# A change to a kernel

A Trainium2 kernel in Tile for eight cores. Each change is traced through the code before it is run; then its result is given, and at the end why.

## The inputs

From the reference program:

~~~python
kernel_name = 'mk_adj_ffn_d1_adj_256_b664ec'
~~~

The reference program's inputs, by name, type and shape, before any split over the cores:

~~~text
x: bfloat16 [3327, 256]
adj: bfloat16 [3327, 3327]
L0_gnn_W: bfloat16 [256, 256]
L0_gnn_We: bfloat16 [8, 1]
L0_gnn_be: bfloat16 [8]
L0_gnn_a_src: bfloat16 [8, 32]
L0_gnn_a_dst: bfloat16 [8, 32]
L0_gnn_Wr: bfloat16 [256, 256]
L0_gnn_br: bfloat16 [256]
L0_ffn_ln1_w: bfloat16 [256]
L0_ffn_ln2_w: bfloat16 [256]
L0_ffn_wq: bfloat16 [256, 256]
L0_ffn_wk: bfloat16 [128, 256]
L0_ffn_wv: bfloat16 [128, 256]
L0_ffn_wo: bfloat16 [256, 256]
L0_ffn_router_w: bfloat16 [8, 256]
L0_ffn_w1: bfloat16 [8, 682, 256]
L0_ffn_w2: bfloat16 [8, 256, 682]
L0_ffn_w3: bfloat16 [8, 682, 256]
~~~

## The kernel

This version passes the check below. Parts that the changes do not touch are left out, as marked.

~~~python
import numpy as np
from concourse import mybir, bass
import concourse.tile as tile
F32, F16, BF16 = mybir.dt.float32, mybir.dt.float16, mybir.dt.bfloat16
U16, U32 = mybir.dt.uint16, mybir.dt.uint32
ALU = mybir.AluOpType
ACT = mybir.ActivationFunctionType
AX = mybir.AxisListType
N, NPAD, M, P, T, C = 3327, 3328, 416, 104, 4, 256
KS = 6
K1 = KS + 1
NV = 24
HID = 682
NKT = 26
GROUPS = [list(range(8))]
HCH = [(j * 128, min(128, HID - j * 128)) for j in range(6)]
WPK = 2 * HID * 2 + 6 * C
def input_shard_spec():
    e = ("core_a", "core_b", "hbm")
    return {"L0_ffn_w1": (e, None, None), "L0_ffn_w2": (e, None, None), "L0_ffn_w3": (e, None, None)}
def _rope_const():
    inv = 1.0 / 10000.0 ** (np.arange(0, 64, 2, dtype=np.float32) / 64)
# ... lines 23 to 33 left out
    return out
def _mask_const():
    r = np.arange(8)[:, None, None]
    u = np.arange(16)[None, :, None]
    v = np.arange(16)[None, None, :]
    out = np.zeros((8, 128, 16), np.float32)
    for c in range(8):
        out[c] = np.where(8 * u + r <= 8 * v + c, 0.0, -1e30).reshape(128, 16)
    return out
def kernel(tc, ins, outs):
# ... lines 44 to 48 left out
    V, S, G, PE, SY = nc.vector, nc.scalar, nc.gpsimd, nc.tensor, nc.sync
# ... lines 50 to 66 left out
    with ExitStack() as st:
        pc = st.enter_context(tc.tile_pool(name="const", bufs=1))
        pd = st.enter_context(tc.tile_pool(name="dramp", bufs=1, space=bass.MemoryType.DRAM))
        def ct(name, shape, dt):
            return pc.tile(shape, dt, name=name)
        xt = ct("xt", [P, T, C], BF16)
# ... lines 73 to 76 left out
        wn = ct("n_L0_gnn_W", [128, 2, C], BF16)
        S.dma_start(out=wn[:], in_=ins["L0_gnn_W"][:, :].rearrange("(a p) c -> p a c", p=128))
        cp = ct("cp", [128, 128 + 128 + 2 * NV + 16], F32)
        S.dma_start(out=cp[:], in_=cpack_d[:, :])
        ident = cp[:, 0:128]
        ltri = cp[0:P, 128:256]
        iotav = cp[0:P, 256:256 + 2 * NV].rearrange("p (a v) -> p a v", a=2)
        hsel = cp[:, 256 + 2 * NV:].rearrange("p (a h) -> p a h", a=2)
        asd = ct("asd", [128, 2, 2], BF16)
        S.dma_start(out=asd[:, 0, :], in_=ins["L0_gnn_a_dst"][:, :].flatten().rearrange("(a p) -> p a", p=128))
        S.dma_start(out=asd[:, 1, :], in_=ins["L0_gnn_a_src"][:, :].flatten().rearrange("(a p) -> p a", p=128))
        idb = ct("idb", [128, 128], BF16)
        V.tensor_copy(idb[:], ident)
        S.preload_act_table_set("natural_log_exp_and_others")
        eps5 = ct("eps5", [128, 1], F32)
# ... lines 92 to 100 left out
        x1 = ct("x1", [P, T, C], F32)
# ... lines 102 to 118 left out
        with ExitStack() as sa:
            pa = sa.enter_context(tc.tile_pool(name="pa", bufs=1))
            pk = sa.enter_context(tc.tile_pool(name="pk", bufs=2))
            pp = sa.enter_context(tc.tile_pool(name="ppA", bufs=1, space=bass.MemoryType.PSUM))
            adv = adj[0:3320, :].rearrange("(m r) c -> r m c", r=8)
            adt = [pa.tile([P, NPAD], BF16, name="adt%d" % t, tag="adt", bufs=3) for t in range(T)]
            for t in range(T):
                V.memset(adt[t][:, N:NPAD], 0.0)
            def load_adj(t):
                if t < 3:
                    SY.dma_start(out=adt[t][:, 0:N], in_=adv[bass.ds(pid, 1), t * P:(t + 1) * P, :].rearrange("o p c -> (o p) c"))
                else:
                    SY.dma_start(out=adt[t][0:103, 0:N], in_=adv[bass.ds(pid, 1), 312:415, :].rearrange("o p c -> (o p) c"))
                    SY.dma_start(out=adt[t][103:104, 0:N], in_=adj[bass.ds(lastr, 1), :])
            dmask = pa.tile([P, 8 * P], BF16, name="dmask")
            SY.dma_start(out=dmask[:], in_=dmask_d[bass.ds(pid, 1), :, :].rearrange("o p j -> (o p) j"))
            load_adj(0)
            dgb = pa.tile([P, T], BF16, name="dgb")
# ... lines 137 to 147 left out
            load_adj(3)
            def load_w(name, rows):
                t = ct("n_" + name, [128, rows // 128, C], BF16)
                SY.dma_start(out=t[:], in_=ins[name][:, :].rearrange("(a p) c -> p a c", p=128))
                return t
# ... lines 153 to 182 left out
            keys = [pa.tile([P, NPAD], U32, name="key%d" % i) for i in range(2)]
            for i in range(2):
                kv16 = keys[i][:].bitcast(U16).rearrange("p (j two) -> p j two", two=2)
                G.iota(kv16[:, :, 0].rearrange("p (m r) -> p m r", r=8), pattern=[[1, M], [M, 8]], base=0, channel_multiplier=0,
                       allow_small_or_imprecise_dtypes=True)
            def transpose_to(dst_fn, src, nchunk, rows=128):
                for a in range(nchunk):
                    for ck in range(2):
                        ps = pp.tile([128, 128], BF16, name="ptr", tag="ptr", bufs=2)
                        PE.transpose(ps[:, 0:rows], src[0:rows, a, ck * 128:(ck + 1) * 128], idb[0:rows, 0:rows])
                        dst_fn(ps, ck, a)
            WT = pa.tile([128, 2, 256], BF16, name="WT")
            WrT = pa.tile([128, 2, 256], BF16, name="WrT")
            def perm_dst(dst):
                def f(ps, ck, a):
                    S.copy(dst[:, ck, :].rearrange("p (d h) -> p h d", h=8)[:, a * 4:(a + 1) * 4, :],
                           ps[:].rearrange("p (h d) -> p h d", d=32))
                return f
            def plain_dst(dst):
                def f(ps, ck, a):
                    S.copy(dst[:, ck, a * 128:(a + 1) * 128], ps[:])
                return f
            def dup_transpose(dst, rot, src, nch):
                nh = 2 * nch
                for ck in range(2):
                    ps = pp.tile([128, 2, 128], BF16, name="pdup", tag="ptr", bufs=2)
                    for a in range(nch):
                        PE.transpose(ps[:, a, :], src[:, a, ck * 128:(ck + 1) * 128], idb[:])
                    flat = ps[:, 0:nch, :].rearrange("p a f -> p (a f)")
                    S.copy(dst[:, ck, :, :, :], flat.rearrange("p (h d) -> p h d", h=nh).unsqueeze(2).to_broadcast([128, nh, 2, 64]))
                    pv = flat.rearrange("p (h two d) -> p h two d", two=2, d=32)
                    for hf in range(2):
                        (S.copy if hf else V.tensor_copy)(
                            rot[:, ck, :, :, hf * 32:hf * 32 + 32], pv[:, :, 1 - hf, :].unsqueeze(2).to_broadcast([128, nh, 2, 32]))
            transpose_to(perm_dst(WT), wn, 2)
            ablk = pa.tile([128, 2, 16], BF16, name="ablk")
            for a in range(2):
                for k in range(2):
                    V.tensor_scalar(ablk[:, a, k * 8:(k + 1) * 8], hsel[:, a, :], asd[:, k, a:a + 1], None, ALU.mult)
            wsd = pa.tile([128, 2, 16], F16, name="wsd")
            for ck in range(2):
                ps = pp.tile([128, 16], F32, name="pwsd", tag="ptr", bufs=2)
                for a in range(2):
                    PE.matmul(ps[:], lhsT=wn[:, a, ck * 128:(ck + 1) * 128], rhs=ablk[:, a, :], start=(a == 0), stop=(a == 1))
                V.tensor_copy(wsd[:, ck, :], ps[:])
            def rsqrt_act(dst, src, eps, tmp):
                S.activation(tmp, src, ACT.Ln, bias=eps)
                S.activation(dst, tmp, ACT.Exp, scale=-0.5)
            xnT = pa.tile([128, 2, 2, M], F16, name="xnT")
            htab = nc.dram_tensor("htab", [NPAD, 272], U16)
            hrow = pa.tile([P, T, 272], U16, name="hrow")
            pay = pa.tile([P, T, 3, 21], F32, name="pay")
            G.memset(pay[:, :, 1:3, 12:13], 0.0)
            Gts = [pa.tile([128, 2, K1, 272], U16, name="Gt%d" % i) for i in range(2)]
            for i in range(2):
                G.memset(Gts[i][96:128, :, KS, :], 0)
            mv = pa.tile([P, T, 2], F32, name="mv")
            rs = pa.tile([P, T], F32, name="rs")
            for t in range(T):
                bs = pk.tile([P, 6], F32, name="bs")
                V.bn_stats(bs[:], xt[:, t, :])
                V.bn_aggr(mv[:, t, :], bs[:])
            lt = pa.tile([P, T], F32, name="lt")
            rsqrt_act(rs[:], mv[:, :, 1], eps5[0:P, :], lt[:])
            for t in range(T):
                xn = pk.tile([P, C], F32, name="xn")
                V.tensor_scalar(xn[:], xt[:, t, :], mv[:, t, 0:1], rs[:, t:t + 1], ALU.subtract, ALU.mult)
                ps = pp.tile([128, 2, P], F32, name="pxn", tag="pxn")
                for ck in range(2):
                    PE.transpose(ps[:, ck, :], xn[:, ck * 128:(ck + 1) * 128], ident[0:P, 0:P])
                hi = xnT[:, 0, :, t * P:(t + 1) * P]
                S.copy(hi, ps[:])
                V.tensor_tensor(xnT[:, 1, :, t * P:(t + 1) * P], ps[:], hi, ALU.subtract)
            def xn_matmul(ps, rhs, t, start, stop):
                for i, (hl, ck) in enumerate(((0, 0), (0, 1), (1, 0), (1, 1))):
                    PE.matmul(ps, lhsT=xnT[:, hl, ck, t * P:(t + 1) * P], rhs=rhs[:, ck, :], start=start and i == 0, stop=stop and i == 3)
            for t in range(T):
                ph = pp.tile([P, 272], F32, name="ph", tag="ph")
                xn_matmul(ph[:, 0:256], WT, t, True, True)
                xn_matmul(ph[:, 256:272], wsd, t, True, True)
                S.copy(hrow[:, t, 0:256].bitcast(F16), ph[:, 0:256])
                S.copy(Gts[t // 2][0:P, t % 2, KS, 0:256].bitcast(F16), ph[:, 0:256])
                V.tensor_copy(hrow[:, t, 256:272].bitcast(F32), ph[:, 256:264])
                G.tensor_copy(Gts[t // 2][0:P, t % 2, KS, 256:272], hrow[:, t, 256:272])
                V.tensor_tensor(pay[:, t, :, 13:21], ph[:, 264:272].unsqueeze(1).to_broadcast([P, 3, 8]),
                                beb[0:P, :].unsqueeze(1).to_broadcast([P, 3, 8]), ALU.add)
            with tc.collective(replica_groups=GROUPS, shared_outs=[htab[:, :]], sems=1) as cc:
                inc = cc.remote_dma_broadcast_einops(
                    htab[:, :].rearrange("(r t p) c -> p r t c", r=8, t=T), hrow[:], remote_sem=cc.sems[0],
                    repeat="R p t c -> S p R t c")
                cc.wait_inc(cc.sems[0], inc, acquire=[htab[:, :]])
            G.memset(vaug[:].bitcast(U32), 0x3C003C00)
            sel = pa.tile([P, T, 3, 128], F32, name="sel")
            G.memset(sel[:, :, 1:3, 0:P], 0.0)
            G.memset(sel[:, :, 0, P:128], 0.0)
            G.tensor_copy(sel[:, :, 0, 0:P], ident[0:P, 0:P].unsqueeze(1).to_broadcast([P, T, P]))
            NSEG = 8
            SEG = NPAD // NSEG
            B3 = [128, K1, 8]
            selT = pa.tile([128, T, 3, P], F32, name="selT")
            zb = pa.tile([128, T, K1, 8], F32, name="zb")
            nov = pa.tile([P, T, 2], F32, name="nov")
            def weights_a():
                transpose_to(perm_dst(WrT), wrn, 2)
                dup_transpose(wqT, wqR, wqn, 2)
                dup_transpose(wkT, wkR, wkn, 1)
            def weights_b():
                transpose_to(plain_dst(wvT), wvn, 1)
                transpose_to(plain_dst(woT), won, 2)
                for ck in range(2):
                    ps = pp.tile([128, 8], BF16, name="prw", tag="ptr", bufs=2)
                    PE.transpose(ps[:], rwn[:, ck * 128:(ck + 1) * 128], idb[0:8, 0:8])
                    V.tensor_copy(rwT[:, ck, :], ps[:])
                brp = pa.tile([1, 256], BF16, name="brp")
                V.tensor_copy(brp[:].rearrange("p (d h) -> p h d", h=8), brn[:].rearrange("p (h d) -> p h d", d=32))
                brp_[0] = brp
            def expert_in(wi, w, pp):
                dst = wpk[:, wi * 2 * HID:(wi + 1) * 2 * HID].rearrange("p (k f) -> p k f", k=2)
                for ck in range(2):
                    for jj in range(0, 6, 3):
                        ps = pp.tile([128, 3, 128], BF16, name="pwt", tag="pv", bufs=2)
                        tot = 0
                        for j in range(jj, jj + 3):
                            o, n = HCH[j]
                            PE.transpose(ps[:, j - jj, 0:n], w[0:n, j, ck * 128:(ck + 1) * 128], idb[0:n, 0:n])
                            tot += n
                        S.copy(dst[:, ck, jj * 128:jj * 128 + tot], ps[:].rearrange("p a b -> p (a b)")[:, 0:tot])
            def weights_c(pp):
                dst = wpk[:, 4 * HID:].rearrange("p (j c) -> p j c", c=C)
                for j in range(6):
                    o, n = HCH[j]
                    ps = pp.tile([128, 256], BF16, name="pw2", tag="pv", bufs=2)
                    for a in range(2):
                        PE.transpose(ps[0:n, a * 128:(a + 1) * 128], w2[:, a, o:o + n], idb[:])
                    S.copy(dst[0:n, j, :], ps[0:n, :])
            brp_ = [None]
            G.memset(wpk[:, 2 * HID * 2:], 0.0)
            for t in range(T):
                key = keys[t % 2]
                win = adt[t][:, 8 * P * t:8 * P * (t + 1)]
                (V if t < 2 else G).tensor_tensor(win, win, dmask[:], ALU.mult)
                S.copy(key[:].bitcast(BF16).rearrange("p (j two) -> p j two", two=2)[:, :, 1], adt[t][:])
                cand = pk.tile([P, NSEG * 8], F32, name="cand")
                kf = key[:].bitcast(F32)
                for s in range(NSEG):
                    V.max(cand[:, s * 8:(s + 1) * 8], kf[:, s * SEG:(s + 1) * SEG])
                top = pk.tile([P, 3, 8], F32, name="top")
                cand2 = pk.tile([P, NSEG * 8], F32, name="cand2")
                V.max(top[:, 0, :], cand[:])
                V.match_replace(cand2[:], top[:, 0, :], cand[:], -1e30)
                V.max(top[:, 1, :], cand2[:])
                V.match_replace(cand2[:], top[:, 1, :], cand2[:], -1e30)
                V.max(top[:, 2, :], cand2[:])
                tf = top[:].rearrange("p a b -> p (a b)")[:, 0:3 * KS]
                V.tensor_copy(pay[:, t, :, 0:KS], tf.bitcast(U16).rearrange("p (s k two) -> p s k two", two=2, k=KS)[:, :, :, 0])
                V.tensor_scalar(pay[:, t, :, KS:2 * KS], tf.bitcast(BF16).rearrange("p (s k two) -> p s k two", two=2, k=KS)[:, :, :, 1],
                                0.0, None, ALU.max)
                G.tensor_copy(pay[:, t, 0, 12:13], dgb[:, t:t + 1])
                ov = pk.tile([P, 2], F32, name="ov")
                V.tensor_scalar(ov[:], pay[:, t, 1:3, KS], 0.0, None, ALU.is_gt)
                V.tensor_scalar(nov[:, t, :], ov[:], -1.0, 1e30, ALU.add, ALU.mult)
                ppos = pp.tile([P, 1], F32, name="ppos", tag="psm", bufs=2)
                for i in range(2):
                    PE.matmul(ppos[:], lhsT=ltri[:, 0:P], rhs=ov[:, i:i + 1], start=(i == 0), stop=(i == 1))
                pos = pk.tile([P, 1], F32, name="pos")
                V.tensor_copy(pos[:], ppos[:])
                for i in range(2):
                    V.tensor_scalar(sel[:, t, 1 + i, P:128], iotav[:, i, :], pos[:], ov[:, i:i + 1], ALU.is_equal, ALU.mult)
                pv = pp.tile([128, 21], F32, name="pv", tag="psm", bufs=2)
                for i in range(3):
                    PE.matmul(pv[:], lhsT=sel[:, t, i, :], rhs=pay[:, t, i, :], start=(i == 0), stop=(i == 2))
                idx = pk.tile([128, KS], U32, name="idx", bufs=T)
                V.tensor_copy(idx[:], pv[:, 0:KS])
                vv = pk.tile([128, K1 + 8], F32, name="vv")
                V.tensor_copy(vv[:], pv[:, KS:21])
                for k in range(KS):
                    G.indirect_dma_start(out=Gts[t // 2][:, t % 2, k, :], out_offset=None, in_=htab[:, :],
                                         in_offset=bass.IndirectOffsetOnAxis(ap=idx[:, k:k + 1], axis=0))
                pst = pp.tile([128, 3, P], F32, name="pst", tag="pst")
                for i in range(3):
                    PE.matmul(pst[:, 0, :], lhsT=sel[:, t, i, :], rhs=ident[0:P, 0:P], start=(i == 0), stop=(i == 2))
                for i in range(2):
                    PE.matmul(pst[:, 1 + i, :], lhsT=sel[:, t, 1 + i, :], rhs=ident[0:P, 0:P], start=True, stop=True)
                S.copy(selT[:, t, :, :], pst[:])
                bias = pk.tile([128, K1], F32, name="bias")
                V.tensor_scalar(bias[:], vv[:, 0:K1], 0.0, -1e30, ALU.is_le, ALU.mult)
                z = zb[:, t, :, :]
                V.tensor_tensor(z, vv[:, 0:K1].unsqueeze(2).to_broadcast(B3), web[:].unsqueeze(1).to_broadcast(B3), ALU.mult)
                V.tensor_tensor(z, z, vv[:, K1:K1 + 8].unsqueeze(1).to_broadcast(B3), ALU.add)
                V.tensor_tensor(z, z, bias[:].unsqueeze(2).to_broadcast(B3), ALU.add)
                if t == 0:
                    weights_a()
                elif t == 1:
                    weights_b()
                    for u in range(T):
                        px = pp.tile([P, 256], F32, name="px", tag="ph")
                        PE.matmul(px[:], lhsT=idb[0:P, 0:P], rhs=xt[:, u, :].rearrange("p (h d) -> p d h", h=8), start=True, stop=False)
                        xn_matmul(px[:], WrT, u, False, False)
                        PE.matmul(px[:], lhsT=ones_r[:, 0:P], rhs=brp_[0][:], start=False, stop=True)
                        S.copy(x1[:, u, :].rearrange("p (h d) -> p d h", h=8), px[:].rearrange("p (d h) -> p d h", h=8))
            Gws, dns = {}, {}
            def combine_a(q):
                Gt = Gts[q]
                ts_ = slice(2 * q, 2 * q + 2)
                B4 = [128, 2, K1, 8]
                z2 = pk.tile(B4, F32, name="z2")
                zf = z2[:].rearrange("p t k h -> p (t k h)")
                V.tensor_tensor(z2[:], zb[:, ts_, :, :], Gt[:, :, :, 256:272].bitcast(F32), ALU.add)
                V.scalar_tensor_tensor(zf, zf, 0.2, zf, ALU.mult, ALU.max)
                zm = pk.tile([128, 2, 8], F32, name="zm")
                V.tensor_reduce(zm[:], z2[:].rearrange("p t k h -> p t h k"), AX.X, ALU.max)
                pmr = pp.tile([P, 2, 2, 8], F32, name="pmr", tag="psm", bufs=2)
                for i in range(2):
                    for u in range(2):
                        PE.matmul(pmr[:, i, u, :], lhsT=selT[:, 2 * q + u, 1 + i, :], rhs=zm[:, u, :], start=True, stop=True)
                mt = pk.tile([P, 3, 2, 8], F32, name="mt")
                V.tensor_tensor(mt[:, 0:2, :, :], pmr[:], nov[:, ts_, :].rearrange("p t i -> p i t").unsqueeze(3).to_broadcast([P, 2, 2, 8]), ALU.add)
                V.tensor_tensor(mt[:, 2, :, :], mt[:, 0, :, :], mt[:, 1, :, :], ALU.max)
                V.tensor_tensor(mt[:, 2, :, :], mt[:, 2, :, :], zm[0:P, :, :], ALU.max)
                pmt = pp.tile([128, 2, 8], F32, name="pmt", tag="psm", bufs=2)
                for u in range(2):
                    for i in range(3):
                        PE.matmul(pmt[:, u, :], lhsT=sel[:, 2 * q + u, i, :], rhs=mt[:, 2, u, :], start=(i == 0), stop=(i == 2))
                V.tensor_tensor(z2[:], z2[:], pmt[:].unsqueeze(2).to_broadcast(B4), ALU.subtract)
                S.activation(z2[:], z2[:], ACT.Exp)
                dn = pk.tile([128, 2, 8], F32, name="dn")
                for u in range(2):
                    Gw = pk.tile([128, K1, 256], F32, name="Gw")
                    V.tensor_tensor(Gw[:].rearrange("p k (d h) -> p k d h", h=8),
                                    Gt[:, u, :, 0:256].bitcast(F16).rearrange("p k (d h) -> p k d h", h=8),
                                    z2[:, u, :, :].unsqueeze(2).to_broadcast([128, K1, 32, 8]), ALU.mult)
                    if u == 0:
                        V.tensor_reduce(dn[:], z2[:].rearrange("p t k h -> p t h k"), AX.X, ALU.add)
                    Gws[2 * q + u], dns[2 * q + u] = Gw, dn
            def combine_b(t):
                Gw, dn = Gws[t], dns[t]
                pn = pp.tile([P, 264], F32, name="pn", tag="pn")
                for k in range(K1):
                    PE.matmul(pn[:, 0:256], lhsT=selT[:, t, 0, :], rhs=Gw[:, k, :], start=(k == 0), stop=(k == KS))
                PE.matmul(pn[:, 256:264], lhsT=selT[:, t, 0, :], rhs=dn[:, t % 2, :], start=True, stop=True)
                rdn = pk.tile([P, 8], F32, name="rdn")
                V.reciprocal(rdn[:], pn[:, 256:264])
                xg = pk.tile([P, 256], F32, name="xg")
                V.tensor_tensor(xg[:].rearrange("p (d h) -> p d h", h=8), pn[:, 0:256].rearrange("p (d h) -> p d h", h=8),
                                rdn[:].unsqueeze(1).to_broadcast([P, 32, 8]), ALU.mult)
                x1v = x1[:, t, :].rearrange("p (h d) -> p d h", h=8)
                V.tensor_tensor(x1v, xg[:].rearrange("p (d h) -> p d h", h=8), x1v, ALU.add)
                bs = pk.tile([P, 6], F32, name="bs2")
                V.bn_stats(bs[:], x1[:, t, :])
                m2 = pk.tile([P, 2], F32, name="m2")
                V.bn_aggr(m2[:], bs[:])
                sc = pk.tile([P, 6], F32, name="sc")
                rsqrt_act(sc[:, 0:1], m2[:, 1:2], eps5[0:P, :], sc[:, 1:2])
                V.tensor_scalar(sc[:, 4:5], m2[:, 0:1], sc[:, 0:1], -1.0, ALU.mult, ALU.mult)
                S.activation(y[:, t, :], x1[:, t, :], ACT.Identity, bias=sc[:, 4:5], scale=sc[:, 0:1])
                V.tensor_scalar(sc[:, 2:3], m2[:, 1:2], sc[:, 0:1], sc[:, 0:1], ALU.mult, ALU.mult)
                rsqrt_act(sc[:, 3:4], sc[:, 2:3], eps6[0:P, :], sc[:, 5:6])
                hh = pk.tile([P, C], F32, name="hh")
                S.activation(hh[:], y[:, t, :], ACT.Copy, scale=sc[:, 3:4])
                ps = pp.tile([128, 2, P], F32, name="phh", tag="pxn")
                for ck in range(2):
                    PE.transpose(ps[:, ck, :], hh[:, ck * 128:(ck + 1) * 128], ident[0:P, 0:P])
                for ck in range(2):
                    hi = hhT[:, ck, t * P:(t + 1) * P]
                    S.activation(hi, ps[:, ck, :], ACT.Copy, scale=lnwf[:, 0, ck:ck + 1])
                    V.scalar_tensor_tensor(hhL[:, ck, t * P:(t + 1) * P], ps[:, ck, :], lnwf[:, 0, ck:ck + 1], hi, ALU.mult, ALU.subtract)
            combine_a(0)
            combine_b(0)
            combine_b(1)
            combine_a(1)
            combine_b(2)
            combine_b(3)
        sw = st.enter_context(ExitStack())
        wall = sw.enter_context(tc.tile_pool(name="pwall", bufs=1)).tile([128, 8, WPK], BF16, name="wall")
        with ExitStack() as sb:
            pb = sb.enter_context(tc.tile_pool(name="pb", bufs=1))
            sq_ = sb.enter_context(ExitStack())
            pq = sq_.enter_context(tc.tile_pool(name="pq", bufs=2))
            qa = pb.tile([128, 4, M], F16, name="qa")
            vo = pq.tile([16, NKT, 128], F16, name="vo", bufs=1)
            kraw = pq.tile([128, 8, 2, M], F16, name="kraw", bufs=1)
            vall = pq.tile([128, NKT, 128], F16, name="vall", bufs=1)
            with tc.tile_pool(name="ppB1", bufs=2, space=bass.MemoryType.PSUM) as pp1:
                def proj(wt, wr, h, dst, lo):
                    p1 = pp1.tile([128, 512], F32, name="pq1", tag="pq1")
                    p2 = pp1.tile([128, 512], F32, name="pq2", tag="pq2")
                    for w, p in ((wt, p1), (wr, p2)):
                        for i, (src, ck) in enumerate(((hhT, 0), (hhT, 1), (hhL, 0), (hhL, 1))):
                            PE.matmul(p[:, 0:M], lhsT=w[:, ck, h, :, :].rearrange("p a d -> p (a d)"), rhs=src[:, ck, :], start=(i == 0), stop=(i == 3))
                    t1 = pq.tile([128, M], F32, name="t1")
                    t2 = pq.tile([128, M], F32, name="t2")
                    V.tensor_tensor(t1[:], p1[:, 0:M], rope[:, 0, :], ALU.mult)
                    V.tensor_tensor(t2[:], p2[:, 0:M], rope[:, 1, :], ALU.mult)
                    V.tensor_tensor(dst, t1[:], t2[:], ALU.add)
                    if lo:
                        G.tensor_tensor(t1[64:128, :], t1[64:128, :], t2[64:128, :], ALU.add)
                        G.tensor_tensor(dst[64:128, :], t1[64:128, :], dst[64:128, :], ALU.subtract)
                for g in range(2):
                    proj(wkT, wkR, g, ko[:, g, :], False)
                G.memset(ko[64:65, :, :], -1.0)
                for k0 in range(0, NKT, 4):
                    kn = min(4, NKT - k0)
                    pv = pp1.tile([16, 4, 128], F32, name="pv", tag="pv")
# ... lines 486 to 490 left out
                with tc.collective(replica_groups=GROUPS, shared_outs=[kraw[:], vall[:], wall[:]], sems=3) as cc:
# ... lines 492 to 498 left out
                    i3 = cc.remote_dma_broadcast_einops(wall[:], wpk[:], remote_sem=cc.sems[2], repeat="R p f -> S p R f")
                    cc.wait_inc(cc.sems[0], i1, acquire=[kraw[:]])
                    cc.wait_inc(cc.sems[1], i2, acquire=[vall[:]])
                    cc.wait_inc(cc.sems[2], i3, acquire=[wall[:]])
                for h in range(4):
                    proj(wqT, wqR, h, qa[:, h, :], True)
                ksq = pq.tile([64, 2, M], BF16, name="ksq", bufs=1)
                S.activation(ksq[:], ko[0:64, :, :], ACT.Square)
                psk = pp1.tile([1, 2, 512], F32, name="psk", tag="psk", bufs=1)
                for g in range(2):
                    PE.matmul(psk[:, g, 0:M], lhsT=ones_c[0:64, :], rhs=ksq[:, g, :], start=True, stop=True)
                kr = pq.tile([1, 2], F32, name="kr", bufs=1)
# ... lines 511 to 513 left out
                qsq = pq.tile([64, 4, M], BF16, name="qsq", bufs=1)
                lq = pq.tile([1, 4, M], F32, name="lq", bufs=1)
                for g in range(2):
                    S.activation(qsq[:, 2 * g:2 * g + 2, :], qa[0:64, 2 * g:2 * g + 2, :], ACT.Square)
                    psq = pp1.tile([1, 2, 512], F32, name="psq", tag="psk", bufs=1)
# ... lines 519 to 529 left out
            pw = sb.enter_context(tc.tile_pool(name="pw", bufs=2))
            yT = pb.tile([128, 2, M], F16, name="yT")
            with tc.tile_pool(name="ppB2", bufs=3, space=bass.MemoryType.PSUM) as pp2, \
                    tc.tile_pool(name="ppB3", bufs=1, space=bass.MemoryType.PSUM) as pp3:
                def scores(kt, g, dst):
                    n = M - 16 * kt
                    for hh_ in range(2):
                        d = dst[:, hh_, :]
                        PE.matmul(d, lhsT=kall[:, g, kt, :, :].rearrange("p r u -> p (r u)"),
                                  rhs=qa[:, 2 * g + hh_, 16 * kt:M], start=True, stop=False)
                        PE.matmul(d[:, 0:16], lhsT=idb[:], rhs=maskb[:], start=False, stop=True)
                for g in range(2):
                    po = pp3.tile([128, 2, 512], F32, name="po", tag="po")
                    for a in range(NKT // 2):
# ... lines 544 to 546 left out
                        ps = pp2.tile([128, 2, 512], F32, name="ps", tag="ps")
                        scores(pair[0], g, ps[:, :, 0:n0])
                        scores(pair[1], g, ps[:, :, n0:W2])
                        pt = pw.tile([128, 2, W2], BF16, name="pt2", bufs=3)
# ... lines 551 to 556 left out
                    rd = pw.tile([128, M], F32, name="rd")
# ... lines 558 to 562 left out
            with tc.tile_pool(name="ppB4", bufs=2, space=bass.MemoryType.PSUM) as pp4:
                for t in range(T):
                    ps = pp4.tile([P, 256], F32, name="pao", tag="pao")
# ... lines 566 to 568 left out
                    bs = pw.tile([P, 6], F32, name="bs3")
                    V.bn_stats(bs[:], x2[:, t, :])
                    m2 = pw.tile([P, 2], F32, name="m3")
                    V.bn_aggr(m2[:], bs[:])
                    sc = pw.tile([P, 4], F32, name="sc3")
                    V.scalar_tensor_tensor(sc[:, 0:1], m2[:, 0:1], m2[:, 0:1], m2[:, 1:2], ALU.mult, ALU.add)
                    rsqrt_act(sc[:, 2:3], sc[:, 0:1], eps6[0:P, :], sc[:, 1:2])
                    fl = pw.tile([P, C], F32, name="fl")
                    V.tensor_scalar(fl[:], x2[:, t, :], sc[:, 2:3], None, ALU.mult)
                    pt = pp4.tile([128, 2, P], F32, name="pfl", tag="pfl")
                    flf = pw.tile([128, 2, P], F32, name="flf")
# ... lines 580 to 584 left out
                    pl = pp4.tile([P, 8], F32, name="pl", tag="pl")
                    for ck in range(2):
                        PE.matmul(pl[:], lhsT=flf[:, ck, :], rhs=rwT[:, ck, :], start=(ck == 0), stop=(ck == 1))
                    lg = pw.tile([P, 8], F32, name="lg")
                    V.tensor_copy(lg[:], pl[:])
                    t8 = pw.tile([P, 8], F32, name="t8")
                    V.max(t8[:], lg[:])
                    sm = pw.tile([P, 4], F32, name="sm")
                    V.tensor_scalar(sm[:, 0:1], t8[:, 0:1], -1.0, None, ALU.mult)
                    ex = pw.tile([P, 8], F32, name="ex")
                    S.activation(ex[:], lg[:], ACT.Exp, bias=sm[:, 0:1], accum_out=sm[:, 1:2])
                    ez = pw.tile([P, 8], F32, name="ez")
# ... lines 597 to 600 left out
        with ExitStack() as sc_:
            pe_ = sc_.enter_context(tc.tile_pool(name="pe", bufs=1))
            ph_ = sc_.enter_context(tc.tile_pool(name="phx", bufs=2))
            ppc = sc_.enter_context(tc.tile_pool(name="ppC", bufs=2, space=bass.MemoryType.PSUM))
            acc = pe_.tile([P, T, C], F32, name="acc")
            G.tensor_tensor(acc[:], x1[:], x2[:], ALU.add)
            for e in range(8):
# ... lines 608 to 610 left out
                hT = ph_.tile([128, 6, M], BF16, name="hT")
                for j in range(6):
                    o, n = HCH[j]
                    p1 = ppc.tile([128, 512], F32, name="p1", tag="p1")
                    p3 = ppc.tile([128, 512], F32, name="p3", tag="p3")
# ... lines 616 to 619 left out
                    sl = ph_.tile([128, M], F32, name="sl")
                    S.activation(sl[0:n, :], p1[0:n, 0:M], ACT.Silu)
                    V.tensor_tensor(hT[0:n, j, :], sl[0:n, :], p3[0:n, 0:M], ALU.mult)
                for t in range(T):
                    py = ppc.tile([P, 256], F32, name="py", tag="py")
# ... lines 625 to 628 left out
            fin = pe_.tile([P, T, C], BF16, name="fin")
            V.tensor_copy(fin[:], acc[:])
            fall = pe_.tile([P, T, 8, C], BF16, name="fall")
            with tc.collective(replica_groups=GROUPS, shared_outs=[fall[:]], sems=1) as cc:
                inc = cc.remote_dma_broadcast_einops(fall[:], fin[:], remote_sem=cc.sems[0], repeat="R p t c -> S p t R c")
                cc.wait_inc(cc.sems[0], inc, acquire=[fall[:]])
            ov = out[0:2496, :].rearrange("(t p r) c -> p t (r c)", t=3, p=P)
            SY.dma_start(out=ov, in_=fall[:, 0:3, :, :].rearrange("p t r c -> p t (r c)"))
# ... lines 637 to 639 left out
~~~

## The check

Each version is built for the chip and then run in the instruction-level simulator with its race detector on. The run must end, and the outputs must be finite and agree with the reference within bounds. A version can fail by a data race, a semaphore race, a deadlock, NaN or inf, wrong values, a read of memory that it has not written, or a refusal by the build. The simulator fills memory that was never written with NaN and refuses most reads of bytes that still belong to an earlier tile. Tile gives a tile its slot at its first write; tiles of one tag take their slots in the order in which the code first writes them, while other ready work may be reordered; a deadlock over slots is found when the kernel is built.

## Change 1, to the kernel above

~~~diff
--- before.py
+++ after.py
@@ -214,72 +214,76 @@
                     for hf in range(2):
                         (S.copy if hf else V.tensor_copy)(
                             rot[:, ck, :, :, hf * 32:hf * 32 + 32], pv[:, :, 1 - hf, :].unsqueeze(2).to_broadcast([128, nh, 2, 32]))
-            transpose_to(perm_dst(WT), wn, 2)
-            ablk = pa.tile([128, 2, 16], BF16, name="ablk")
-            for a in range(2):
-                for k in range(2):
-                    V.tensor_scalar(ablk[:, a, k * 8:(k + 1) * 8], hsel[:, a, :], asd[:, k, a:a + 1], None, ALU.mult)
-            wsd = pa.tile([128, 2, 16], F16, name="wsd")
-            for ck in range(2):
-                ps = pp.tile([128, 16], F32, name="pwsd", tag="ptr", bufs=2)
+            with tc.high_priority():
+                transpose_to(perm_dst(WT), wn, 2)
+                ablk = pa.tile([128, 2, 16], BF16, name="ablk")
                 for a in range(2):
-                    PE.matmul(ps[:], lhsT=wn[:, a, ck * 128:(ck + 1) * 128], rhs=ablk[:, a, :], start=(a == 0), stop=(a == 1))
-                V.tensor_copy(wsd[:, ck, :], ps[:])
-            def rsqrt_act(dst, src, eps, tmp):
-                S.activation(tmp, src, ACT.Ln, bias=eps)
-                S.activation(dst, tmp, ACT.Exp, scale=-0.5)
-            xnT = pa.tile([128, 2, 2, M], F16, name="xnT")
-            htab = nc.dram_tensor("htab", [NPAD, 272], U16)
-            hrow = pa.tile([P, T, 272], U16, name="hrow")
-            pay = pa.tile([P, T, 3, 21], F32, name="pay")
-            G.memset(pay[:, :, 1:3, 12:13], 0.0)
-            Gts = [pa.tile([128, 2, K1, 272], U16, name="Gt%d" % i) for i in range(2)]
-            for i in range(2):
-                G.memset(Gts[i][96:128, :, KS, :], 0)
-            mv = pa.tile([P, T, 2], F32, name="mv")
-            rs = pa.tile([P, T], F32, name="rs")
-            for t in range(T):
-                bs = pk.tile([P, 6], F32, name="bs")
-                V.bn_stats(bs[:], xt[:, t, :])
-                V.bn_aggr(mv[:, t, :], bs[:])
-            lt = pa.tile([P, T], F32, name="lt")
-            rsqrt_act(rs[:], mv[:, :, 1], eps5[0:P, :], lt[:])
-            for t in range(T):
-                xn = pk.tile([P, C], F32, name="xn")
-                V.tensor_scalar(xn[:], xt[:, t, :], mv[:, t, 0:1], rs[:, t:t + 1], ALU.subtract, ALU.mult)
-                ps = pp.tile([128, 2, P], F32, name="pxn", tag="pxn")
+                    for k in range(2):
+                        V.tensor_scalar(ablk[:, a, k * 8:(k + 1) * 8], hsel[:, a, :], asd[:, k, a:a + 1], None, ALU.mult)
+                wsd = pa.tile([128, 2, 16], F16, name="wsd")
                 for ck in range(2):
-                    PE.transpose(ps[:, ck, :], xn[:, ck * 128:(ck + 1) * 128], ident[0:P, 0:P])
-                hi = xnT[:, 0, :, t * P:(t + 1) * P]
-                S.copy(hi, ps[:])
-                V.tensor_tensor(xnT[:, 1, :, t * P:(t + 1) * P], ps[:], hi, ALU.subtract)
-            def xn_matmul(ps, rhs, t, start, stop):
-                for i, (hl, ck) in enumerate(((0, 0), (0, 1), (1, 0), (1, 1))):
-                    PE.matmul(ps, lhsT=xnT[:, hl, ck, t * P:(t + 1) * P], rhs=rhs[:, ck, :], start=start and i == 0, stop=stop and i == 3)
-            for t in range(T):
-                ph = pp.tile([P, 272], F32, name="ph", tag="ph")
-                xn_matmul(ph[:, 0:256], WT, t, True, True)
-                xn_matmul(ph[:, 256:272], wsd, t, True, True)
-                S.copy(hrow[:, t, 0:256].bitcast(F16), ph[:, 0:256])
-                S.copy(Gts[t // 2][0:P, t % 2, KS, 0:256].bitcast(F16), ph[:, 0:256])
-                V.tensor_copy(hrow[:, t, 256:272].bitcast(F32), ph[:, 256:264])
-                G.tensor_copy(Gts[t // 2][0:P, t % 2, KS, 256:272], hrow[:, t, 256:272])
-                V.tensor_tensor(pay[:, t, :, 13:21], ph[:, 264:272].unsqueeze(1).to_broadcast([P, 3, 8]),
-                                beb[0:P, :].unsqueeze(1).to_broadcast([P, 3, 8]), ALU.add)
-            with tc.collective(replica_groups=GROUPS, shared_outs=[htab[:, :]], sems=1) as cc:
-                inc = cc.remote_dma_broadcast_einops(
-                    htab[:, :].rearrange("(r t p) c -> p r t c", r=8, t=T), hrow[:], remote_sem=cc.sems[0],
-                    repeat="R p t c -> S p R t c")
-                cc.wait_inc(cc.sems[0], inc, acquire=[htab[:, :]])
+                    ps = pp.tile([128, 16], F32, name="pwsd", tag="ptr", bufs=2)
+                    for a in range(2):
+                        PE.matmul(ps[:], lhsT=wn[:, a, ck * 128:(ck + 1) * 128], rhs=ablk[:, a, :], start=(a == 0), stop=(a == 1))
+                    V.tensor_copy(wsd[:, ck, :], ps[:])
+                def rsqrt_act(dst, src, eps, tmp):
+                    S.activation(tmp, src, ACT.Ln, bias=eps)
+                    S.activation(dst, tmp, ACT.Exp, scale=-0.5)
+                xnT = pa.tile([128, 2, 2, M], F16, name="xnT")
+                htab = nc.dram_tensor("htab", [NPAD, 272], U16)
+                hrow = pa.tile([P, T, 272], U16, name="hrow")
+                pay = pa.tile([P, T, 3, 21], F32, name="pay")
+                G.memset(pay[:, :, 1:3, 12:13], 0.0)
+                Gts = [pa.tile([128, 2, K1, 272], U16, name="Gt%d" % i) for i in range(2)]
+                for i in range(2):
+                    G.memset(Gts[i][96:128, :, KS, :], 0)
+                mv = pa.tile([P, T, 2], F32, name="mv")
+                rs = pa.tile([P, T], F32, name="rs")
+                for t in range(T):
+                    bs = pk.tile([P, 6], F32, name="bs")
+                    V.bn_stats(bs[:], xt[:, t, :])
+                    V.bn_aggr(mv[:, t, :], bs[:])
+                lt = pa.tile([P, T], F32, name="lt")
+                rsqrt_act(rs[:], mv[:, :, 1], eps5[0:P, :], lt[:])
+                for t in range(T):
+                    xn = pk.tile([P, C], F32, name="xn")
+                    V.tensor_scalar(xn[:], xt[:, t, :], mv[:, t, 0:1], rs[:, t:t + 1], ALU.subtract, ALU.mult)
+                    ps = pp.tile([128, 2, P], F32, name="pxn", tag="pxn")
+                    for ck in range(2):
+                        PE.transpose(ps[:, ck, :], xn[:, ck * 128:(ck + 1) * 128], ident[0:P, 0:P])
+                    hi = xnT[:, 0, :, t * P:(t + 1) * P]
+                    S.copy(hi, ps[:])
+                    V.tensor_tensor(xnT[:, 1, :, t * P:(t + 1) * P], ps[:], hi, ALU.subtract)
+                def xn_matmul(ps, rhs, t, start, stop):
+                    for i, (hl, ck) in enumerate(((0, 0), (0, 1), (1, 0), (1, 1))):
+                        PE.matmul(ps, lhsT=xnT[:, hl, ck, t * P:(t + 1) * P], rhs=rhs[:, ck, :], start=start and i == 0, stop=stop and i == 3)
+                for t in range(T):
+                    ph = pp.tile([P, 272], F32, name="ph", tag="ph")
+                    xn_matmul(ph[:, 0:256], WT, t, True, True)
+                    xn_matmul(ph[:, 256:272], wsd, t, True, True)
+                    S.copy(hrow[:, t, 0:256].bitcast(F16), ph[:, 0:256])
+                    S.copy(Gts[t // 2][0:P, t % 2, KS, 0:256].bitcast(F16), ph[:, 0:256])
+                    V.tensor_copy(hrow[:, t, 256:272].bitcast(F32), ph[:, 256:264])
+                    G.tensor_copy(Gts[t // 2][0:P, t % 2, KS, 256:272], hrow[:, t, 256:272])
+                    V.tensor_tensor(pay[:, t, :, 13:21], ph[:, 264:272].unsqueeze(1).to_broadcast([P, 3, 8]),
+                                    beb[0:P, :].unsqueeze(1).to_broadcast([P, 3, 8]), ALU.add)
+                with tc.collective(replica_groups=GROUPS, shared_outs=[htab[:, :]], sems=1) as cc:
+                    inc = cc.remote_dma_broadcast_einops(
+                        htab[:, :].rearrange("(r t p) c -> p r t c", r=8, t=T), hrow[:], remote_sem=cc.sems[0],
+                        repeat="R p t c -> S p R t c")
+                    cc.wait_inc(cc.sems[0], inc, acquire=[htab[:, :]])
             G.memset(vaug[:].bitcast(U32), 0x3C003C00)
             sel = pa.tile([P, T, 3, 128], F32, name="sel")
             G.memset(sel[:, :, 1:3, 0:P], 0.0)
             G.memset(sel[:, :, 0, P:128], 0.0)
             G.tensor_copy(sel[:, :, 0, 0:P], ident[0:P, 0:P].unsqueeze(1).to_broadcast([P, T, P]))
+            selb = pa.tile([P, T, 3, 128], BF16, name="selb")
+            G.tensor_copy(selb[:], sel[:])
+            selTb = pa.tile([128, T, 2, P], BF16, name="selTb")
             NSEG = 8
             SEG = NPAD // NSEG
             B3 = [128, K1, 8]
-            selT = pa.tile([128, T, 3, P], F32, name="selT")
+            selT = pa.tile([128, T, P], F32, name="selT")
             zb = pa.tile([128, T, K1, 8], F32, name="zb")
             nov = pa.tile([P, T, 2], F32, name="nov")
             def weights_a():
@@ -348,6 +352,7 @@
                 V.tensor_copy(pos[:], ppos[:])
                 for i in range(2):
                     V.tensor_scalar(sel[:, t, 1 + i, P:128], iotav[:, i, :], pos[:], ov[:, i:i + 1], ALU.is_equal, ALU.mult)
+                S.copy(selb[:, t, 1:3, P:128], sel[:, t, 1:3, P:128])
                 pv = pp.tile([128, 21], F32, name="pv", tag="psm", bufs=2)
                 for i in range(3):
                     PE.matmul(pv[:], lhsT=sel[:, t, i, :], rhs=pay[:, t, i, :], start=(i == 0), stop=(i == 2))
@@ -360,10 +365,11 @@
                                          in_offset=bass.IndirectOffsetOnAxis(ap=idx[:, k:k + 1], axis=0))
                 pst = pp.tile([128, 3, P], F32, name="pst", tag="pst")
                 for i in range(3):
-                    PE.matmul(pst[:, 0, :], lhsT=sel[:, t, i, :], rhs=ident[0:P, 0:P], start=(i == 0), stop=(i == 2))
+                    PE.matmul(pst[:, 0, :], lhsT=selb[:, t, i, :], rhs=idb[0:P, 0:P], start=(i == 0), stop=(i == 2))
                 for i in range(2):
-                    PE.matmul(pst[:, 1 + i, :], lhsT=sel[:, t, 1 + i, :], rhs=ident[0:P, 0:P], start=True, stop=True)
-                S.copy(selT[:, t, :, :], pst[:])
+                    PE.matmul(pst[:, 1 + i, :], lhsT=selb[:, t, 1 + i, :], rhs=idb[0:P, 0:P], start=True, stop=True)
+                S.copy(selTb[:, t, :, :], pst[:, 1:3, :])
+                S.copy(selT[:, t, :], pst[:, 0, :])
                 bias = pk.tile([128, K1], F32, name="bias")
                 V.tensor_scalar(bias[:], vv[:, 0:K1], 0.0, -1e30, ALU.is_le, ALU.mult)
                 z = zb[:, t, :, :]
@@ -381,45 +387,36 @@
                         PE.matmul(px[:], lhsT=ones_r[:, 0:P], rhs=brp_[0][:], start=False, stop=True)
                         S.copy(x1[:, u, :].rearrange("p (h d) -> p d h", h=8), px[:].rearrange("p (d h) -> p d h", h=8))
             Gws, dns = {}, {}
-            def combine_a(q):
-                Gt = Gts[q]
-                ts_ = slice(2 * q, 2 * q + 2)
-                B4 = [128, 2, K1, 8]
-                z2 = pk.tile(B4, F32, name="z2")
-                zf = z2[:].rearrange("p t k h -> p (t k h)")
-                V.tensor_tensor(z2[:], zb[:, ts_, :, :], Gt[:, :, :, 256:272].bitcast(F32), ALU.add)
+            def combine_a(t):
+                Gt = Gts[t // 2][:, t % 2, :, :]
+                z2 = pk.tile(B3, F32, name="z2")
+                zf = z2[:].rearrange("p k h -> p (k h)")
+                V.tensor_tensor(z2[:], zb[:, t, :, :], Gt[:, :, 256:272].bitcast(F32), ALU.add)
                 V.scalar_tensor_tensor(zf, zf, 0.2, zf, ALU.mult, ALU.max)
-                zm = pk.tile([128, 2, 8], F32, name="zm")
-                V.tensor_reduce(zm[:], z2[:].rearrange("p t k h -> p t h k"), AX.X, ALU.max)
-                pmr = pp.tile([P, 2, 2, 8], F32, name="pmr", tag="psm", bufs=2)
+                zm = pk.tile([128, 8], BF16, name="zm")
+                V.tensor_reduce(zm[:], z2[:].rearrange("p k h -> p h k"), AX.X, ALU.max)
+                pmr = pp.tile([P, 2, 8], F32, name="pmr", tag="psm", bufs=2)
                 for i in range(2):
-                    for u in range(2):
-                        PE.matmul(pmr[:, i, u, :], lhsT=selT[:, 2 * q + u, 1 + i, :], rhs=zm[:, u, :], start=True, stop=True)
-                mt = pk.tile([P, 3, 2, 8], F32, name="mt")
-                V.tensor_tensor(mt[:, 0:2, :, :], pmr[:], nov[:, ts_, :].rearrange("p t i -> p i t").unsqueeze(3).to_broadcast([P, 2, 2, 8]), ALU.add)
-                V.tensor_tensor(mt[:, 2, :, :], mt[:, 0, :, :], mt[:, 1, :, :], ALU.max)
-                V.tensor_tensor(mt[:, 2, :, :], mt[:, 2, :, :], zm[0:P, :, :], ALU.max)
-                pmt = pp.tile([128, 2, 8], F32, name="pmt", tag="psm", bufs=2)
-                for u in range(2):
-                    for i in range(3):
-                        PE.matmul(pmt[:, u, :], lhsT=sel[:, 2 * q + u, i, :], rhs=mt[:, 2, u, :], start=(i == 0), stop=(i == 2))
-                V.tensor_tensor(z2[:], z2[:], pmt[:].unsqueeze(2).to_broadcast(B4), ALU.subtract)
+                    PE.matmul(pmr[:, i, :], lhsT=selTb[:, t, i, :], rhs=zm[:], start=True, stop=True)
+                mt = pk.tile([P, 8], BF16, name="mt")
+                V.scalar_tensor_tensor(mt[:], pmr[:, 0, :], nov[:, t, 0:1], zm[0:P, :], ALU.add, ALU.max)
+                V.scalar_tensor_tensor(mt[:], pmr[:, 1, :], nov[:, t, 1:2], mt[:], ALU.add, ALU.max)
+                pmt = pp.tile([128, 8], F32, name="pmt", tag="psm", bufs=2)
+                for i in range(3):
+                    PE.matmul(pmt[:], lhsT=selb[:, t, i, :], rhs=mt[:], start=(i == 0), stop=(i == 2))
+                V.tensor_tensor(z2[:], z2[:], pmt[:].unsqueeze(1).to_broadcast(B3), ALU.subtract)
                 S.activation(z2[:], z2[:], ACT.Exp)
-                dn = pk.tile([128, 2, 8], F32, name="dn")
-                for u in range(2):
-                    Gw = pk.tile([128, K1, 256], F32, name="Gw")
-                    V.tensor_tensor(Gw[:].rearrange("p k (d h) -> p k d h", h=8),
-                                    Gt[:, u, :, 0:256].bitcast(F16).rearrange("p k (d h) -> p k d h", h=8),
-                                    z2[:, u, :, :].unsqueeze(2).to_broadcast([128, K1, 32, 8]), ALU.mult)
-                    if u == 0:
-                        V.tensor_reduce(dn[:], z2[:].rearrange("p t k h -> p t h k"), AX.X, ALU.add)
-                    Gws[2 * q + u], dns[2 * q + u] = Gw, dn
+                Gw = pk.tile([128, K1, 256], F32, name="Gw")
+                V.tensor_tensor(Gw[:].rearrange("p k (d h) -> p k d h", h=8),
+                                Gt[:, :, 0:256].bitcast(F16).rearrange("p k (d h) -> p k d h", h=8),
+                                z2[:].unsqueeze(2).to_broadcast([128, K1, 32, 8]), ALU.mult)
+                gs = pk.tile([128, 264], F32, name="gs")
+                V.tensor_reduce(gs[:, 256:264], z2[:].rearrange("p k h -> p h k"), AX.X, ALU.add)
+                V.tensor_reduce(gs[:, 0:256], Gw[:].rearrange("p k c -> p c k"), AX.X, ALU.add)
+                Gws[t] = gs
             def combine_b(t):
-                Gw, dn = Gws[t], dns[t]
                 pn = pp.tile([P, 264], F32, name="pn", tag="pn")
-                for k in range(K1):
-                    PE.matmul(pn[:, 0:256], lhsT=selT[:, t, 0, :], rhs=Gw[:, k, :], start=(k == 0), stop=(k == KS))
-                PE.matmul(pn[:, 256:264], lhsT=selT[:, t, 0, :], rhs=dn[:, t % 2, :], start=True, stop=True)
+                PE.matmul(pn[:], lhsT=selT[:, t, :], rhs=Gws[t][:], start=True, stop=True)
                 rdn = pk.tile([P, 8], F32, name="rdn")
                 V.reciprocal(rdn[:], pn[:, 256:264])
                 xg = pk.tile([P, 256], F32, name="xg")
@@ -438,7 +435,8 @@
                 V.tensor_scalar(sc[:, 2:3], m2[:, 1:2], sc[:, 0:1], sc[:, 0:1], ALU.mult, ALU.mult)
                 rsqrt_act(sc[:, 3:4], sc[:, 2:3], eps6[0:P, :], sc[:, 5:6])
                 hh = pk.tile([P, C], F32, name="hh")
-                S.activation(hh[:], y[:, t, :], ACT.Copy, scale=sc[:, 3:4])
+                V.tensor_tensor(sc[:, 3:4], sc[:, 3:4], sc[:, 0:1], ALU.mult)
+                V.tensor_scalar(hh[:], x1[:, t, :], m2[:, 0:1], sc[:, 3:4], ALU.subtract, ALU.mult)
                 ps = pp.tile([128, 2, P], F32, name="phh", tag="pxn")
                 for ck in range(2):
                     PE.transpose(ps[:, ck, :], hh[:, ck * 128:(ck + 1) * 128], ident[0:P, 0:P])
@@ -447,11 +445,10 @@
                     S.activation(hi, ps[:, ck, :], ACT.Copy, scale=lnwf[:, 0, ck:ck + 1])
                     V.scalar_tensor_tensor(hhL[:, ck, t * P:(t + 1) * P], ps[:, ck, :], lnwf[:, 0, ck:ck + 1], hi, ALU.mult, ALU.subtract)
             combine_a(0)
-            combine_b(0)
-            combine_b(1)
-            combine_a(1)
-            combine_b(2)
-            combine_b(3)
+            for t in range(T):
+                if t + 1 < T:
+                    combine_a(t + 1)
+                combine_b(t)
         sw = st.enter_context(ExitStack())
         wall = sw.enter_context(tc.tile_pool(name="pwall", bufs=1)).tile([128, 8, WPK], BF16, name="wall")
         with ExitStack() as sb:
~~~

### Trace

1. The diff, hunk by hunk.
   - Hunk 1 wraps the code from `transpose_to(perm_dst(WT), wn, 2)` to the `htab` collective in `with tc.high_priority():`. The statements are otherwise the same.
   - It adds `selb` (BF16 [104,4,3,128]), filled by `G.tensor_copy(selb[:], sel[:])`, and `selTb` (BF16 [128,4,2,104]). `selT` shrinks to [128,4,104].
   - Hunk 2 adds `S.copy(selb[:, t, 1:3, P:128], sel[:, t, 1:3, P:128])` per t.
   - Hunk 3 builds `pst` from `selb` and `idb`, and evacuates it with two ScalarE copies.
   - Hunk 4 makes `combine_a` work per t, with `zm` and `mt` in BF16. A sum over k moves to VectorE (`gs`), and `combine_b` uses one matmul.
   - Hunk 5 computes `hh` from `x1`, `m2` and `sc` on VectorE.
   - Hunk 6 changes the order to a0, a1, b0, a2, b1, a3, b2, b3.

2. `high_priority`. Does pulling this region ahead break a data edge or a slot order? Tiles of a tag are still first written in code order: `ptr` takes the two WT transposes per chunk, then `pwsd`, and `pxn` and `ph` follow in t order. The collective sends `hrow`, whose writers are ScalarE and VectorE copies from `ph`. Those depend on the loads of `xt`, `wn`, `asd` and `cp`, all printed earlier or in left-out lines. The names `rsqrt_act` and `xn_matmul` stay in the function's scope, since a `with` makes none. No cycle appears in the printed lines.

3. The writers of `sel` before the new copy, with P = 104 and 128 columns.
   - `G.memset(sel[:, :, 1:3, 0:P], 0.0)` covers planes 1 and 2, columns 0..103.
   - `G.memset(sel[:, :, 0, P:128], 0.0)` covers plane 0, columns 104..127.
   - `G.tensor_copy(sel[:, :, 0, 0:P], ...)` covers plane 0, columns 0..103.
   
   That leaves planes 1 and 2, columns 104..127: 2 × 24 = 48 elements per t, or 192 FP32 values (768 bytes) per partition.

4. Who writes those 48 columns? The only writer is `V.tensor_scalar(sel[:, t, 1 + i, P:128], iotav[:, i, :], pos[:], ...)`, inside the t loop. It stands after the line `G.tensor_copy(selb[:], sel[:])` in code. Can Tile place the copy after those writes? The copy is traced first, so against it the later VectorE writes are write-after-read and must wait for it. The copy therefore reads before t = 0 writes anything, on every schedule.

5. What does that copy read? `sel` is allocated once in `pa` with bufs=1, and its slot is given at its first write, the memset. Nothing else fills columns 104..127 of planes 1 and 2. The bytes are the simulator's NaN fill, or leftovers if the space belonged to an earlier tile. The access pattern `sel[:]` names all 12 × 128 = 1536 elements per partition, 192 of which were never written. The source read is thus of memory this version has not written.

6. Does a later line close it? For t = 0, `S.copy(selb[:, t, 1:3, P:128], ...)` replaces the NaN in `selb` before `PE.matmul(pst[:, 0, :], lhsT=selb[:, t, i, :], ...)`, and likewise for t = 1, 2 and 3. The final values in `selb` are therefore sound and no NaN reaches `pst` from there. That repairs the destination, but the source read has already happened. The check counts a read of unwritten memory as a failure.

7. `pst` and PSUM. Plane 0 is a group of three with start on i = 0. Planes 1 and 2 are single matmuls with start=True. The Trainium skill's PSUM page says a first matmul clears the written bits of the whole 2 KiB bank. On TensorE, matmuls complete in program order, so plane 0's group is finished before plane 1 starts, and its data stay. The tile is 3 × 104 × 4 = 1248 bytes, inside one bank. Both operands are BF16, and a 0/1 selection is exact.

8. `combine_a` numbers. Is a BF16 maximum harmful? `mt` is subtracted through `pmt` from the row and from its overflow slots alike, so the softmax ratio keeps the same shift. A masked entry becomes −1e30, then −2e29 after the 0.2 factor, finite in BF16. An empty slot has `pmt` 0, so its exponent is exp(−2e29) = 0. A row with every edge masked would see a rounding gap between BF16 and FP32 at 2e29, but that needs `dgb` ≤ 0, and the lines filling `dgb` are left out.

9. Operand rules. `V.scalar_tensor_tensor(mt[:], pmr[:, 0, :], nov[:, t, 0:1], zm[0:P, :], ...)` has one PSUM tensor, one SBUF tensor and an SBUF [P,1] scalar, all starting at partition 0. `V.tensor_reduce(zm[:], ..., ALU.max)` writes BF16 but takes a maximum and does not accumulate a sum. The sums into `gs` are FP32. Whether the builder objects to the BF16 maximum is not stated by the Trainium skill, which leaves some doubt.

10. Slots of `gs` (bufs 2): a0 takes slot 0 and a1 takes slot 1. b0 reads slot 0, a2 reuses slot 0, and b1 reads slot 1. a3 takes slot 1, then b2 and b3 finish. Each reuse follows the reader in code, and `Gw` is read inside its own `combine_a`. `psm` holds `pmr` and `pmt` in two slots, each released by VectorE reads before the next pair.

11. The sum over k before one matmul with `selT` is the same linear sum, and the denominators ride in columns 256..263. The width of 264 FP32 is 1056 bytes, one bank. In hunk 5, `sc[:, 3:4]` becomes the product of both reciprocal roots. `(x1 - mean)` times it equals the old `y` scaled by the second one. Both column writes precede `hh`.

12. Weighing. The arithmetic, banks, slots and order of the rewritten parts hold on the printed lines. The fault is the whole-tile `G.tensor_copy(selb[:], sel[:])` over 192 unwritten values per partition, met on every schedule and before the t loop's own `sel` writes. The lesser possibilities are a build objection to the BF16 maximum, or the NaN being named as such on the way. The forecast is a failure by a read of memory that was never written.

Verdict before the run: it reads memory that it has not written, or goes out of bounds (chance of passing: 10 in 100).

### Result

The version read memory that it had not written, or went out of bounds.

~~~text
concourse.bass_interp.WorkerFailure: Worker process crashed during simulation: 1 (exit code 1), 2 (exit code 1), 3 (exit code 1), 4 (exit code 1), 5 (exit code 1), 6 (exit code 1), 7 (exit code 1), 8 (exit code 1)
Worker 1 raised RuntimeError: Attempt to read data for sbuf tensor sel_387 (id: 80) accessed memory that's partially uninitialized
(The other workers' errors are in this exception's `raised`, and on stderr.)
~~~

## Trying a fix

Step 5 found this fault: `sel_387` in the message is the `sel` read whole by `G.tensor_copy(selb[:], sel[:])`, of which step 3 counts 192 values unwritten. The repair can copy only the written blocks; the per-`t` ScalarE copy already supplies the rest of `selb`.

~~~diff
--- before.py
+++ after.py
@@ -279,5 +279,6 @@
             G.tensor_copy(sel[:, :, 0, 0:P], ident[0:P, 0:P].unsqueeze(1).to_broadcast([P, T, P]))
             selb = pa.tile([P, T, 3, 128], BF16, name="selb")
-            G.tensor_copy(selb[:], sel[:])
+            G.tensor_copy(selb[:, :, 0, :], sel[:, :, 0, :])
+            G.tensor_copy(selb[:, :, 1:3, 0:P], sel[:, :, 1:3, 0:P])
             selTb = pa.tile([128, T, 2, P], BF16, name="selTb")
             NSEG = 8
~~~

Plane 0 is fully written by a memset and the identity copy, and columns 0 to 103 of planes 1 and 2 by the other memset, so both new reads are covered. The per-`t` copy fills the last 24 columns before any matmul reads them. No tile is added, so space is unchanged. The failing run reached simulation, which makes a build refusal unlikely. The remaining risk is a numeric or ordering fault in the later rewritten code, which the early stop could have hidden. Chance of passing: 87 in 100.

The patched version passed the check.

The pass confirms the repair; the patched version was not run on a chip. Splitting the copy cures the fault, since both reads cover only written blocks. It gives up no part of the change: `selb` gets the same values and the per-`t` copy stands. The code shows no other place to mend. No run tested the priority region, the BF16 maximum or the new `hh` alone, so none of them is proven by itself.

## Why change 1 failed

The deciding rule comes from the stated check: a copy's read of memory that was never written fails, even where every value read that way is later replaced. Before the change, `sel` was read only plane by plane, in the matmuls of the `t` loop and in the `pmt` matmuls of `combine_a`, each after the `V.tensor_scalar` writes for that `t`.

By the code, a chip would likely suffer no harm from this read: `S.copy(selb[:, t, 1:3, P:128], ...)` replaces that `t`'s stale values before the first matmul that reads `selb` for that `t`. Not run on a chip.

The trace in hindsight. The forecast was right. Steps 3 to 5 decided it, and they hold. Step 6 rightly keeps the source read apart from the repaired destination. Step 8 rested partly on left-out lines that fill `dgb`. The failing run had already reached the simulation, which settles step 9's doubt about the build. The patched version keeps the BF16 maximum, the high-priority region and the new slot order, and its pass shows that together they meet the check in the simulator.

To carry over. When a change adds a whole-tile copy or cast of a tile that later code fills in parts, add up the regions written before the copy; a later overwrite of the destination does not excuse the read of unwritten source bytes.
